# A change to a kernel

A Trainium2 kernel in raw Bass. Each change is traced through the code before it is run; then its result is given, and at the end why.

## The inputs

From the reference program:

~~~python
kernel_name = 'mk_gnn_resnorm_d2_gnn_r8_73b5a0'
~~~

The reference program's inputs, by name, type and shape:

~~~text
x: float32 [12500, 128]
src: int32 [200000]
dst: int32 [200000]
L0_gnn_W_heads: float32 [8, 128, 64]
L0_gnn_a_heads: float32 [8, 128]
L0_gnn_gamma_h: float32 [8, 64]
L0_gnn_beta_h: float32 [8, 64]
L0_gnn_W_out: float32 [512, 128]
L0_gnn_a_out: float32 [256]
L0_gnn_gamma_o: float32 [128]
L0_gnn_beta_o: float32 [128]
L0_gnn_W_res: float32 [128, 128]
L0_gnn_b_res: float32 [128]
L1_gnn_Wl0: float32 [128, 128]
L1_gnn_Wr0: float32 [128, 128]
L1_gnn_b0: float32 [128]
L1_gnn_g0: float32 [128]
L1_gnn_be0: float32 [128]
L1_gnn_rm0: float32 [128]
L1_gnn_rv0: float32 [128]
L1_gnn_Wl1: float32 [128, 128]
L1_gnn_Wr1: float32 [128, 128]
L1_gnn_b1: float32 [128]
L1_gnn_g1: float32 [128]
L1_gnn_be1: float32 [128]
L1_gnn_rm1: float32 [128]
L1_gnn_rv1: float32 [128]
~~~

## The kernel

This version passes the check below. Parts that the changes do not touch are left out, as marked.

~~~python
from contextlib import ExitStack
import numpy as np
import concourse.bass as bass
from concourse import mybir
F32 = mybir.dt.float32
I32 = mybir.dt.int32
I16 = mybir.dt.int16
BF16 = mybir.dt.bfloat16
ALU = mybir.AluOpType
ACT = mybir.ActivationFunctionType
AX = mybir.AxisListType.X
ds = bass.ds
N = 12500
E = 200000
D = 128
H = 8
DH = 64
NP_ = 125
NT = N // NP_
TC = 4
CH = TC * NP_
NC = N // CH
EP = 125
ET = E // EP
TH = 8
# ... lines 26 to 28 left out
WIN = 22
NS = 5
SN = N // NS
NV = NS + 1
WHOLE = NS
SW = SN + WIN
NW = N + WIN
HP = H // 2
# ... lines 37 to 41 left out
SLOPE = 0.2
BN_EPS = 1e-5
LN_EPS = 1e-5
DEN_EPS = 1e-10
TINY = 1.2e-38
BIG = 1e30
class Links:
    def __init__(self, eng, sem, base=0):
        self.eng, self.sem, self.base, self.k = eng, sem, base, 0
    def __call__(self, ins):
        self.k += 1
        ins.then_inc(self.sem, 1)
        self.eng.wait_ge(self.sem, self.base + self.k)
def by_chunk(eng, *stages):
    with eng.Fori(0, NC // 2) as i:
        for stage in stages:
            for u in range(2):
                stage(i * 2, u)
    for stage in stages[:len(stages) * (NC % 2)]:
        stage(NC - 1, 0)
def gnn_kernel(nc, x, src_t, dst_t, dst, W_heads, a_heads, gamma_h, beta_h, W_out, a_out, gamma_o, beta_o,
               W_res, b_res, Wl0, Wr0, b0, g0, be0, rm0, rv0, Wl1, Wr1, b1, g1, be1, rm1, rv1, out):
    ctx = ExitStack()
    with ctx:
        def sb(name, shape, dt=F32):
            return ctx.enter_context(nc.sbuf_tensor(name, shape, dt))
        def psb(name, shape):
            return ctx.enter_context(nc.psum_tensor(name, shape, F32))
        def part(buf, p, at, *dims):
            n = int(np.prod(dims))
            names = "abc"[:len(dims)]
            v = buf[0:p, at:at + n]
            if len(dims) == 1:
                return v
            return v.rearrange(f"p ({' '.join(names)}) -> p {' '.join(names)}", **dict(zip(names, dims)))
        def sem(name):
            return ctx.enter_context(nc.semaphore(name))
        def dram(name, shape, dt=F32):
            return nc.dram_tensor(name, shape, dt).ap()
        t_gat0 = dram("t_gat0", (N, ROW0))
        t_gat1 = dram("t_gat1", (N, ROW1))
        t_sage0 = dram("t_sage0", (N, D))
# ... lines 84 to 97 stand in the diff
        basef = sb("basef", [EP, NV, NPAIR], I16)
        basei = acc[0:EP, 2048:2048 + NV * NPAIR].bitcast(I32)
# ... lines 100 to 115 left out
        smax = sb("smax", [EP, TH, H])
# ... lines 117 to 120 left out
        ident = sb("ident", [128, 128])
        identb = sb("identb", [128, 128], BF16)
# ... lines 123 to 129 stand in the diff
        wa = sb("wa", [128, 2 * H])
        prod = acc[:, 0:HP * D]
        woa = sb("woa", [128, HP, D + 2])
        wob = part(acc, 128, 16768, HP, D + 2)
# ... lines 134 to 142 left out
        brow = sb("brow", [1, D + 2])
        bres = sb("bres", [1, D])
        w_a = sb("w_a", [128, D])
        w_b = sb("w_b", [128, D])
        stg = sb("stg", [128, 2, CH])
        vrow = stg[:, :, :].rearrange("p u n -> p (u n)")[:, 0:5 * D].rearrange("p (i n) -> p i n", i=5)
# ... lines 149 to 157 stand in the diff
        nres = part(acc, NP_, 5120, NT, K0)
        nw3 = acc[0:NP_, 7168:7168 + NT * 3 * K0 // 2].bitcast(BF16).rearrange("p (t k) -> p t k", t=NT)
# ... lines 160 to 172 left out
        xt = part(acc, NP_, 12544, 2, TC, D)
        ht = part(acc, NP_, 12544 + 2 * TC * D, 2, TC, D)
        zt = part(acc, NP_, 12544 + 4 * TC * D, 2, TC, D)
        rowb = part(acc, NP_, 12544 + 4 * TC * D, 2, TC, ROW0)
# ... lines 177 to 189 stand in the diff
        cst = sem("cst")
        cst_l = sem("cst_l")
        alone = sem("alone")
        phase = sem("phase")
        sp_in = sem("sp_in")
# ... lines 195 to 203 left out
        mx_diag = sem("mx_diag")
        mx_bc = sem("mx_bc")
# ... lines 206 to 212 stand in the diff
        idx_in = [sem(f"idx_in{i}") for i in range(2)]
        rows_in = [sem(f"rows_in{i}") for i in range(2)]
# ... lines 215 to 228 left out
        fl_ps = sem("fl_ps")
        fl_sb = sem("fl_sb")
# ... lines 231 to 246 stand in the diff
        ENGINES = 5
        def phase_end(eng, k):
            eng.drain().then_inc(phase, 1)
            eng.wait_ge(phase, ENGINES * k)
        def node_ranges(eng, spec, run, after=None):
# ... lines 252 to 278 left out
        def value(eng, reg, most=MAX_HALVES):
# ... lines 280 to 309 left out
            def store(e, u):
                eng.wait_ge(S["row"], e + (u + 1 + primed))
                eng.dma_start(rows_of(table, e + u), src[:, u, :, 0:width]).then_inc(S[f"out{u}"], 16)
            def stored(e, u):
                eng.wait_ge(S[f"out{u}"], e * 8 + 16)
                eng.sem_inc(S["stored"], 1)
            by_chunk(eng, store, stored)
        @block.gpsimd
        def _(eng):
# ... lines 319 to 322 left out
            eng.memset(ones[:, :], 1.0).then_inc(cst, 1)
            eng.memset(zeros[:, :], 0.0).then_inc(cst, 1)
            link(eng.memset(ident[:, :], 0.0))
            link(eng.memset(sel[:, :, :], 0.0))
            eng.affine_select(out=ident[:, :], in_=ident[:, :], compare_op=ALU.not_equal, fill=1.0, base=0,
# ... lines 328 to 335 stand in the diff
                     allow_small_or_imprecise_dtypes=True).then_inc(cst, 1)
            eng.iota(pidx[:, 1:2], pattern=[[0, 1]], base=SB, channel_multiplier=-1,
                     allow_small_or_imprecise_dtypes=True).then_inc(cst, 1)
            eng.sem_inc(adx_ready, 2)
            eng.sem_inc(sums_ps, 2 * PAIRS)
            eng.sem_inc(sums_used, 2 * PAIRS)
            eng.sem_inc(rhs_ready, PAIRS)
# ... lines 343 to 349 stand in the diff
            pool_store(eng, n_x, 0, rowb, t_gat0, ROW0)
            phase_end(eng, 2)
# ... lines 352 to 371 left out
        def sp_pass(eng, spec, regs, bases):
# ... lines 373 to 377 left out
            def run(s0, v, lo, hi, w0):
# ... lines 379 to 402 left out
                for half in range(2):
# ... lines 404 to 411 stand in the diff
                    eng.dma_start(y1_d[p, :, ds(s * SN + ck * CH, CH)], stg[:, u, :]).then_inc(fl_out[u], 16)
                    for k in ([i - 1] if i else []) + ([i] if i == NCHUNK - 1 else []):
                        eng.wait_ge(fl_out[k % 2], s * (16 * NCHUNK // 2) + 16 * (k // 2 + 1))
                        eng.sem_inc(fl_free, 1)
            node_ranges(eng, spec, run, after)
        def sp_node(eng, S, first, second=None):
            def load(e, u):
                eng.wait_ge(S["stored"], e + (u + 1))
                eng.dma_start(xt[:, u, :, :], rows_of(first, e + u)).then_inc(S[f"in{u}"], 16)
                if second is not None:
                    eng.dma_start(ht[:, u, :, :], rows_of(second, e + u)).then_inc(S[f"in{u}"], 16)
            by_chunk(eng, load)
        def chunk(src, at):
            return src[:, :, ds(at, CH)].rearrange("c p n -> p c n")
        @block.sync
        def _(eng):
# ... lines 428 to 433 left out
            def load(dst_, src_, **kw):
                eng.dma_start(dst_, src_, **kw).then_inc(sp_in, 16)
                n_in[0] += 1
            def store(dst_, src_):
                eng.dma_start(dst_, src_).then_inc(sp_out, 16)
                n_out[0] += 1
# ... lines 440 to 460 left out
            eng.wait_ge(sp_in, 16 * n_in[0])
            phase_end(eng, 1)
# ... lines 463 to 505 stand in the diff
            phase_end(eng, 8)
            sp_pass(eng, S0, regs, bases)
            phase_end(eng, 9)
            def sage_weights(Wl, Wr, vectors):
# ... lines 510 to 513 left out
                eng.wait_ge(sp_in, 16 * n_in[0])
# ... lines 515 to 522 left out
            sp_node(eng, n_fin[2], t_sage0, t_sage1)
# ... lines 524 to 530 stand in the diff
            def front(blk, half, first):
                f = count(eng, nf, MAX_HALVES)
                eng.wait_ge(oht_ps, f)
                eng.activation(oht[:, :, :], p_oht[0:3 * WIN, :, 0:EP], ACT.Copy).then_inc(oht_sb, 1)
            def main(blk, half, next_front):
                m = count(eng, nm, MAX_HALVES)
                eng.wait_ge(exp_arg, m)
                eng.activation(wgt[:, half, :, 0:h], s_d[:, :, 0:h], ACT.Exp).then_inc(wgt_ready, 1)
                next_front()
            def after(s):
                for i in range(NCHUNK):
                    u = i % 2
                    eng.wait_ge(fl_ps, s * NCHUNK + (i + 1))
# ... lines 544 to 558 stand in the diff
                cols = acc[:, ds((e + u) * CH, CH)]
                if affine:
                    ins = eng.activation(aT[:, u, :], cols, ACT.Identity, bias=shf[:, 0:1], scale=scl[:, 0:1])
                else:
                    ins = eng.activation(aT[:, u, :], cols, ACT.Copy)
                ins.then_inc(S["acp"], 1)
                eng.wait_ge(S["xps"], e + (u + 1))
                eng.activation(xT[:, u, :], psc[:, u, 0:CH], ACT.Copy).then_inc(S["xsb"], 1)
# ... lines 567 to 574 left out
        def _(eng):
            nf, nm, nxt = (eng.alloc_register(f"{n}_act") for n in ("nf", "nm", "nxt"))
            eng.reg_mov(nf, 0)
# ... lines 578 to 617 stand in the diff
            phase_end(eng, 11)
# ... lines 619 to 624 left out
        def pe_pass(eng, spec, regs):
# ... lines 626 to 685 left out
            def run(s0, v, lo, hi, w0):
# ... lines 687 to 691 left out
                for q in range(PAIRS):
# ... lines 693 to 704 stand in the diff
                eng.wait_ge(S["xsb"], e + (u + 1))
                for t in range(TC):
# ... lines 707 to 713 stand in the diff
                eng.wait_ge(S["xsb"], e + (u + 3))
# ... lines 715 to 722 stand in the diff
        @block.tensor
        def _(eng):
# ... lines 725 to 728 left out
            eng.wait_ge(cst, 8)
            eng.wait_ge(cand_ready, 1)
            eng.transpose(p_den[0:NCAND, 0:SB], cand[:, :], ident[0:SB, 0:SB]).then_inc(cand_t, 1)
            eng.wait_ge(lh_col, 1)
            eng.matmul(p_adx[0:1, 0:NCAND], ccol[:, 0:1], ident[0:NCAND, 0:NCAND], start=True, stop=True).then_inc(lh_row, 1)
            phase_end(eng, 1)
# ... lines 735 to 759 stand in the diff
                last = eng.matmul(p_den[0:1, 0:D + 2], shf[:, p:p + 1], woa[:, p, :], start=(p == 0), stop=(p == HP - 1))
# ... lines 761 to 768 stand in the diff
                    for p in range(HP):
# ... lines 770 to 807 stand in the diff
                self.eng, self.sem, self.reg, self.k = eng, sem_, reg, 0
                self.base = eng.snap(reg, min_val=0, max_val=16 * MAX_HALVES)
            def __call__(self, ins):
                self.k += 1
                ins.then_inc(self.sem, 1)
                self.eng.wait_ge(self.sem, self.base + self.k)
            def end(self):
                self.eng.reg_add(self.reg, self.reg, self.k)
        def dve_pass(eng, spec, regs, bases):
# ... lines 817 to 821 left out
            def run(s0, v, lo, hi, w0):
# ... lines 823 to 883 left out
                def add_sums(half, before=None):
                    kk = count(eng, nk, MAX_HALVES)
                    link = DynLinks(eng, dve_w, nl)
                    for q in range(PAIRS):
                        if before:
                            before(q)
                        at = eng.snap(bases[q], min_val=0, max_val=spec["cols"])
# ... lines 891 to 897 stand in the diff
                        link(eng.tensor_tensor(a, a, sums(q, h).rearrange("p (h j) -> p h j", h=h), ALU.add))
                        eng.sem_inc(sums_used, 1)
# ... lines 900 to 907 left out
            def after(s):
# ... lines 909 to 911 left out
                eng.sem_inc(rng_done, 1)
                for i in range(NCHUNK):
                    p, ck = i % HP, i // HP
# ... lines 915 to 922 stand in the diff
        def _(eng):
            regs = [eng.alloc_register(f"{n}_dve") for n in ("nb", "nf", "nm", "nk", "nxt", "nl")]
            bases = [eng.alloc_register(f"base_dve{q}") for q in range(PAIRS)]
            for r in regs:
# ... lines 927 to 946 stand in the diff
                    link(eng.tensor_copy(nw3[:, :, r * k:(r + 1) * k], rest))
                    if r < 2:
                        link(tt(nres[:, :, 0:k], rest, nw3[:, :, r * k:(r + 1) * k], ALU.subtract))
                        rest = nres[:, :, 0:k]
                eng.sem_inc(win_ready, 1)
# ... lines 952 to 1009 left out
            def score_rows(e, u):
                eng.wait_ge(S[f"in{u}"], e * 8 + 16)
                eng.tensor_copy(rowb[:, u, :, 0:D], xt[:, u, :, :])
                eng.wait_ge(S["mps"], e + (u + 3))
                sc = psa[0:NP_, u, 0:TC * 2 * H].rearrange("p (t k) -> p t k", t=TC)
                eng.tensor_copy(rowb[:, u, :, D:D + H], sc[:, :, 0:H]).then_inc(S["row"], 1)
# ... lines 1016 to 1052 stand in the diff
            def inverse_sqrt(out_, var, eps, k):
                link(ts(out_, var, eps, None, ALU.add))
                eng.sem_inc(sqrt_arg, 1)
# ... lines 1056 to 1067 left out
            eng.sem_inc(bn_ready, 1)
            eng.wait_ge(bias_ps, 1)
# ... lines 1070 to 1084 stand in the diff
            link(eng.memset(smax[:, :, :], -BIG))
            link(eng.memset(s1col[:, :], float(N)))
# ... lines 1087 to 1094 stand in the diff
                cols = acc[:, ds((e + u) * CH, CH)]
# ... lines 1096 to 1114 stand in the diff
                    own(last)
                    eng.sem_inc(alone, 1)
                    for t in range(TC):
                        last = eng.bn_aggr(lnmv[:, u, t, :], lnst[:, u, t, :])
                    own(last)
                    own(ts(lnr[:, u, :], lnmv[:, u, :, 1], LN_EPS, None, ALU.add))
                    eng.sem_inc(S["var"], 1)
                def scale(e, u):
                    own = Links(eng, S["own_b"], (e + u) * 2)
                    eng.wait_ge(S["std"], e + (u + 1))
                    own(eng.reciprocal(lnr[:, u, :], lnr[:, u, :]))
                    for t in range(TC):
                        z = zt[:, u, t, :]
                        last = ts(z, z, lnmv[:, u, t, 0:1], lnr[:, u, t:t + 1], ALU.subtract, ALU.mult)
# ... lines 1129 to 1156 stand in the diff
                inverse_sqrt(rv_, rv_, BN_EPS, k)
                link(tt(g_, g_, rv_, ALU.mult))
                link(tt(w_a[:, :], w_a[:, :], g_, ALU.mult))
                link(tt(w_b[:, :], w_b[:, :], g_, ALU.mult))
# ... lines 1161 to 1187 stand in the diff
    from concourse.bass_utils import run_bass_kernel_spmd
    def by_tile(a):
# ... lines 1190 to 1211 left out
~~~

## The check

Each version is built for the chip and then run in the instruction-level simulator with its race detector on. The run must end, and the outputs must be finite and agree with the reference within bounds. A version can fail by a data race, a semaphore race, a deadlock, NaN or inf, wrong values, a read of memory that it has not written, or a refusal by the build. The simulator fills memory that was never written with NaN and refuses most reads of bytes that still belong to an earlier tile.

## Change 1, to the kernel above

~~~diff
--- before.py
+++ after.py
@@ -84,14 +84,14 @@
         t_sage1 = dram("t_sage1", (N, D))
         win0_d = dram("win0_d", (3, NW, K0), BF16)
         win1_d = dram("win1_d", (3, NW, K1), BF16)
-        dsc0_d = dram("dsc0_d", (H, N))
-        dsc1_d = dram("dsc1_d", (1, N))
-        den0_d = dram("den0_d", (H, N))
+        bnd0_d = dram("bnd0_d", (NP_, NT * H))
+        bnd1_d = dram("bnd1_d", (NP_, NT))
         y1_d = dram("y1_d", (HP, D, N))
         base_d = dram("base_d", (NV, NPAIR), I32)
         baser_d = dram("baser_d", (NV, NPAIR), I32)
         acc = sb("acc", [128, H * SW])
-        den = sb("den", [H, NW])
+        den = sb("den", [3 * H, NW])
+        recT = den[:, :].bitcast(BF16)
         acc8 = acc[:, :].rearrange("p (h n) -> p h n", h=H)
         dstf = sb("dstf", [EP, ET], I16)
         dsti = acc[0:EP, 0:ET].bitcast(I32)
@@ -123,7 +123,10 @@
         iota_w = sb("iota_w", [EP, WIN])
         ones = sb("ones", [128, CH])
         zeros = sb("zeros", [128, 128])
-        sel = sb("sel", [H, HP, 128])
+        sel = part(acc, 3 * H, 17800, HP, 128)
+        selb = sb("selb", [3 * H, HP, 128], BF16)
+        onesb = sb("onesb", [3, 128], BF16)
+        rcnt = sb("rcnt", [NP_, NT])
         w_sb = acc[:, 14400:14400 + H * DH].rearrange("p (h j) -> p h j", h=H)
         wz = sb("wz", [128, H, 128])
         a_bc = acc[:, 16384:16384 + 2 * H * DH].rearrange("p (h j) -> p h j", h=H)
@@ -149,9 +152,7 @@
         col1 = sb("col1", [128, 2 * H])
         amax = sb("amax", [128, H])
         a8 = sb("a8", [H, 1])
-        m8 = sb("m8", [H, 1])
         t8 = sb("t8", [H, H])
-        big8 = sb("big8", [H, 128])
         nsc = part(acc, NP_, 0, NT, 2 * H)
         nwin = part(acc, NP_, 2048, NT, K0)
         nlr = part(acc, NP_, 4096, NT, H)
@@ -177,13 +178,17 @@
         xT = part(acc, 128, 16768, 2, CH)
         aT = part(acc, 128, 16768 + 2 * CH, 2, CH)
         y1 = part(acc, 128, 8192, 2, HP, CH)
-        d8, q8, e8, r8 = (part(acc, H, 12544 + 2 * CH * i, 2, CH) for i in range(4))
+        dslot = part(acc, H, 12544, 2, CH)
+        bnode, dnode, rest = (part(acc, NP_, at, NT * H) for at in (13600, 18488, 15700))
+        rparts = acc[0:NP_, 17288:17288 + NT * 3 * H // 2].bitcast(BF16).rearrange("p (t k) -> p t k", t=NT)
+        rslot = acc[0:NP_, 16600:16600 + TC * 3 * H].bitcast(BF16).rearrange("p (u t k) -> p u t k", u=2, t=TC)
         lnst = sb("lnst", [NP_, 2, TC, 6])
         lnmv = sb("lnmv", [NP_, 2, TC, 2])
         lnr = sb("lnr", [NP_, 2, TC])
         psa = psb("psa", [128, 4, 512])
         psc = psb("psc", [128, 4, 512])
         p_oht = psc[:, 0, :].bitcast(BF16).rearrange("p (t n) -> p t n", t=TH)
+        p_turn = [psc[:, u, :].bitcast(BF16).rearrange("p (t n) -> p t n", t=2 * TC) for u in range(2)]
         p_adx = psc[:, 1, :]
         p_den = psc[:, 2, :]
         p_dens = (psc[:, 2, :], psc[:, 3, :])
@@ -206,7 +211,6 @@
         win_ready = sem("win_ready")
         sqrt_arg = sem("sqrt_arg")
         sqrt_done = sem("sqrt_done")
-        m_ready = sem("m_ready")
         bn_ready = sem("bn_ready")
         bias_ps = sem("bias_ps")
         bias_sb = sem("bias_sb")
@@ -231,16 +235,15 @@
         fl_out = [sem(f"fl_out{i}") for i in range(2)]
         fl_free = sem("fl_free")
         rng_done = sem("rng_done")
-        den_out = sem("den_out")
         def phase_sems(name, plain, primed=()):
             S = {k: sem(f"{name}_{k}") for k in tuple(plain) + tuple(primed)}
             S["primed"] = [S[k] for k in primed]
             return S
-        n_x = phase_sems("n_x", ("in0", "in1", "xps", "row", "out0", "out1"), ("xsb", "mps", "msb", "asb", "stored"))
-        n_bn = phase_sems("n_bn", ("in0", "in1", "add", "bound", "expd", "rec", "bc", "row", "stat", "own", "out0", "out1"))
-        n_msg = phase_sems("n_msg", ("in0", "in1", "out0", "out1"), ("mps", "row", "msb", "dsb", "used", "stored"))
-        n_gn = phase_sems("n_gn", ("in0", "in1", "add", "bound", "expd", "rec", "bc", "own"), ("row",))
-        n_c = [phase_sems(f"n_c{k}", ("rec", "bc", "own")) for k in range(2)]
+        n_x = phase_sems("n_x", ("in0", "in1", "xps", "row", "out0", "out1"), ("xsb", "mps", "msb", "stored"))
+        n_bn = phase_sems("n_bn", ("in0", "in1", "bc"), ("row", "stat"))
+        n_msg = phase_sems("n_msg", ("in0", "in1", "bc", "out0", "out1"), ("nrm", "mps", "row", "msb", "stored"))
+        n_gn = phase_sems("n_gn", ("bc",), ("row",))
+        n_den = [phase_sems(f"n_d{k}", ("cp", "dif", "ex", "parts", "rs"), ("ps", "dn", "tps", "rt")) for k in range(3)]
         n_fin = [phase_sems(f"n_f{k}", ("in0", "in1", "xps", "acp", "var", "std", "row", "own_a", "own_b", "out0", "out1"),
                             ("xsb", "mps", "msb", "stored")) for k in range(3)]
         block = ctx.enter_context(nc.Block())
@@ -328,8 +331,12 @@
                               pattern=[[-1, 128]], channel_multiplier=1).then_inc(cst, 1)
             for r in range(2):
                 v = sel[:, :, r * DH:(r + 1) * DH]
-                eng.affine_select(out=v, in_=v, compare_op=ALU.not_equal, fill=1.0, base=-r,
-                                  pattern=[[-2, HP], [0, DH]], channel_multiplier=1).then_inc(cst, 1)
+                for k in range(3):
+                    ins = eng.affine_select(out=v, in_=v, compare_op=ALU.not_equal, fill=1.0, base=-H * k - r,
+                                            pattern=[[-2, HP], [0, DH]], channel_multiplier=1)
+                    if k < 2:
+                        link(ins)
+                ins.then_inc(cst, 1)
             eng.iota(iota_w[:, :], pattern=[[1, WIN]], base=0, channel_multiplier=0,
                      allow_small_or_imprecise_dtypes=True).then_inc(cst, 1)
             eng.iota(pidx[:, 0:1], pattern=[[0, 1]], base=1, channel_multiplier=1,
@@ -343,7 +350,7 @@
             eng.sem_inc(den_ps, 1)
             eng.sem_inc(fl_sb, 2)
             eng.sem_inc(fl_free, 2)
-            for S in (n_x, n_bn, n_msg, n_gn, *n_fin):
+            for S in (n_x, n_bn, n_msg, n_gn, *n_den, *n_fin):
                 for s_ in S["primed"]:
                     eng.sem_inc(s_, 2)
             phase_end(eng, 1)
@@ -404,8 +411,6 @@
                     eng.wait_ge(idx_in[half], value(eng, ni) * 16)
                 eng.sem_inc(alone, 1)
             def after(s):
-                eng.wait_ge(rng_done, s + 1)
-                eng.dma_start(den0_d[:, ds(s * SN, SN)], den[:, 0:SN]).then_inc(den_out, 16)
                 for i in range(NCHUNK):
                     p, ck, u = i % HP, i // HP, i % 2
                     eng.wait_ge(fl_sb, s * NCHUNK + (i + 1 + 2))
@@ -463,43 +468,31 @@
             sp_node(eng, n_x, x)
             eng.wait_ge(win_ready, 1)
             store_windows(win0_d, K0)
-            eng.wait_ge(n_x["asb"], NC + 2)
-            store(dsc0_d, den[:, 0:N])
+            store(bnd0_d, bnode)
             eng.wait_ge(sp_out, 16 * n_out[0])
             phase_end(eng, 2)
             sp_pass(eng, G0, regs, bases)
-            eng.wait_ge(den_out, 16 * NS)
             phase_end(eng, 3)
-            S = n_bn
+            load(bnode[:, :], bnd0_d)
             def load_chunk(e, u):
-                eng.dma_start(y1[:, u, :, :], chunk(y1_d, (e + u) * CH)).then_inc(S[f"in{u}"], 16)
-                eng.dma_start(d8[:, u, :], den0_d[:, ds((e + u) * CH, CH)]).then_inc(S[f"in{u}"], 16)
-                eng.dma_start(q8[:, u, :], dsc0_d[:, ds((e + u) * CH, CH)]).then_inc(S[f"in{u}"], 16)
-            def store_chunk(e, u):
-                eng.wait_ge(S["row"], e + (u + 1))
-                eng.dma_start(chunk(y1_d, (e + u) * CH), y1[:, u, :, :]).then_inc(S[f"out{u}"], 16)
-            def chunk_free(e, u):
-                eng.wait_ge(S["stat"], e + (u + 1))
-                eng.wait_ge(S[f"out{u}"], e * 8 + 16)
-                eng.sem_inc(alone, 1)
-            by_chunk(eng, load_chunk, store_chunk, chunk_free)
+                eng.wait_ge(n_bn["stat"], e + (u + 1))
+                eng.dma_start(y1[:, u, :, :], chunk(y1_d, (e + u) * CH)).then_inc(n_bn[f"in{u}"], 16)
+            by_chunk(eng, load_chunk)
+            eng.wait_ge(sp_in, 16 * n_in[0])
             phase_end(eng, 4)
             def load_again(e, u):
-                eng.wait_ge(n_msg["used"], e + (u + 1))
+                eng.wait_ge(n_msg["mps"], e + (u + 1))
                 eng.dma_start(y1[:, u, :, :], chunk(y1_d, (e + u) * CH)).then_inc(n_msg[f"in{u}"], 16)
             by_chunk(eng, load_again)
             eng.wait_ge(win_ready, 2)
             store_windows(win1_d, K1)
-            store(dsc1_d, den[0:1, 0:N])
+            store(bnd1_d, bnode[:, 0:NT])
             eng.wait_ge(sp_out, 16 * n_out[0])
             phase_end(eng, 5)
             sp_pass(eng, G1, regs, bases)
             phase_end(eng, 6)
+            load(bnode[:, 0:NT], bnd1_d)
             load(w_a[:, :], W_res)
-            def load_scores(e, u):
-                eng.wait_ge(n_gn["row"], e + (u + 1))
-                eng.dma_start(q8[0:1, u, :], dsc1_d[:, ds((e + u) * CH, CH)]).then_inc(n_gn[f"in{u}"], 16)
-            by_chunk(eng, load_scores)
             eng.wait_ge(sp_in, 16 * n_in[0])
             phase_end(eng, 7)
             sp_node(eng, n_fin[0], x)
@@ -524,7 +517,9 @@
             phase_end(eng, 14)
         LOADS_1 = 16 * 11
         LOADS_T = 16 * 13
-        LOADS_10 = LOADS_T + 16 + 16 * 7
+        LOADS_4 = LOADS_T + 16
+        LOADS_7 = LOADS_4 + 16 * 2
+        LOADS_10 = LOADS_7 + 16 * 7
         LOADS_13 = LOADS_10 + 16 * 7
         def act_pass(eng, spec, nf, nm, nxt):
             h = spec["heads"]
@@ -544,15 +539,24 @@
                     eng.wait_ge(fl_free, s * NCHUNK + (i + 1))
                     eng.activation(stg[:, u, :], psa[:, u, 0:CH], ACT.Copy).then_inc(fl_sb, 1)
             node_ranges(eng, spec, lambda s0, v, lo, hi, w0: halves(eng, lo, hi, nxt, front, main), after)
-        def act_bound(eng, S, h, loads):
-            eng.wait_ge(m_ready, 1 if h == H else 2)
-            def add(e, u):
-                eng.wait_ge(S[f"in{u}"], e * (8 * loads) + 16 * loads)
-                eng.activation(e8[0:h, u, :], q8[0:h, u, :], ACT.Identity, bias=a8[0:h, 0:1]).then_inc(S["add"], 1)
-            def exponential(e, u):
-                eng.wait_ge(S["bound"], e + (u + 1))
-                eng.activation(e8[0:h, u, :], r8[0:h, u, :], ACT.Exp, bias=m8[0:h, 0:1], scale=-1.0).then_inc(S["expd"], 1)
-            by_chunk(eng, add, exponential)
+        def act_den(eng, S, h):
+            def copy(e, u):
+                eng.wait_ge(S["ps"], e + (u + 1))
+                eng.activation(dslot[0:h, u, :], den[0:h, ds((e + u) * CH, CH)], ACT.Copy).then_inc(S["cp"], 1)
+            by_chunk(eng, copy)
+        def act_reciprocals(eng, S, h):
+            eng.wait_ge(S["dif"], 1)
+            eng.activation(rest[:, 0:NT * h], rest[:, 0:NT * h], ACT.Exp, scale=-1.0).then_inc(S["ex"], 1)
+            eng.wait_ge(S["parts"], 1)
+            def chunk_parts(e, u):
+                eng.wait_ge(S["tps"], e + (u + 1))
+                eng.activation(rslot[:, u, :, 0:3 * h], rparts[:, ds((e + u) * TC, TC), 0:3 * h],
+                               ACT.Copy).then_inc(S["rs"], 1)
+            def turned(e, u):
+                eng.wait_ge(S["tps"], e + (u + 3))
+                eng.activation(recT[0:3 * h, ds((e + u) * CH, CH)].rearrange("p (t n) -> p t n", t=TC),
+                               p_turn[u][0:3 * h, 0:TC, 0:NP_], ACT.Copy).then_inc(S["rt"], 1)
+            by_chunk(eng, chunk_parts, turned)
         def act_node(eng, S, affine, norm):
             def copies(e, u):
                 eng.wait_ge(S["mps"], e + (u + 1))
@@ -578,40 +582,43 @@
             eng.reg_mov(nm, 0)
             eng.wait_ge(cst, 8)
             eng.activation(identb[:, :], ident[:, :], ACT.Copy)
+            eng.activation(selb[:, :, :], sel[:, :, :], ACT.Copy)
+            eng.activation(onesb[:, :], ones[0:3, 0:128], ACT.Copy)
             phase_end(eng, 1)
             S = n_x
             def copy_x(e, u):
                 eng.wait_ge(S["mps"], e + (u + 1))
                 eng.wait_ge(S["xps"], e + (u + 1))
                 eng.activation(xT[:, u, :], psc[:, u, 0:CH], ACT.Copy).then_inc(S["xsb"], 1)
-            def copy_scores(e, u):
-                eng.wait_ge(S["mps"], e + (u + 3))
-                eng.activation(den[:, ds((e + u) * CH, CH)], psc[0:H, 2 + u, 0:CH], ACT.Copy).then_inc(S["asb"], 1)
-            by_chunk(eng, copy_x, copy_scores)
+            by_chunk(eng, copy_x)
             phase_end(eng, 2)
             act_pass(eng, G0, nf, nm, nxt)
             phase_end(eng, 3)
-            act_bound(eng, n_bn, H, 3)
+            act_den(eng, n_den[0], H)
+            act_reciprocals(eng, n_den[0], H)
             act_sqrt(eng, scl[:, :], 1)
             phase_end(eng, 4)
             S = n_msg
             def copy_rows(e, u):
                 eng.wait_ge(S["mps"], e + (u + 3))
                 eng.wait_ge(S["stored"], e + (u + 1))
-                eng.wait_ge(S["msb"], e + (u + 1))
-                eng.activation(rowb[:, u, :, 0:D + 2].rearrange("p (a b) k -> p a b k", a=2),
-                               psa[0:NP_, 2 * u:2 * u + 2, 0:2 * (D + 2)].rearrange("p a (b k) -> p a b k", b=2),
-                               ACT.Copy).then_inc(S["row"], 1)
+                products = psa[0:NP_, 2 * u:2 * u + 2, 0:2 * (D + 2)].rearrange("p a (b k) -> p a b k", b=2)
+                eng.activation(nsc[:, ds((e + u) * TC, TC), 0:2].rearrange("p (a b) k -> p a b k", a=2),
+                               products[:, :, :, D:D + 2], ACT.Copy).then_inc(S["msb"], 1)
+                eng.activation(rowb[:, u, :, 0:D + 1].rearrange("p (a b) k -> p a b k", a=2),
+                               products[:, :, :, 0:D + 1], ACT.Copy).then_inc(S["row"], 1)
             by_chunk(eng, copy_rows)
             phase_end(eng, 5)
             act_pass(eng, G1, nf, nm, nxt)
             phase_end(eng, 6)
-            act_bound(eng, n_gn, 1, 1)
+            act_den(eng, n_den[1], 1)
+            act_reciprocals(eng, n_den[1], 1)
             act_sqrt(eng, scl[:, 0:1], 2)
             phase_end(eng, 7)
             act_node(eng, n_fin[0], True, True)
             phase_end(eng, 8)
             phase_end(eng, 9)
+            act_den(eng, n_den[2], 1)
             act_sqrt(eng, vrow[:, 4, :], 3)
             phase_end(eng, 10)
             act_node(eng, n_fin[1], False, False)
@@ -693,12 +700,31 @@
                     eng.matmul(sums(q, h), zeros[:, :], ones[:, 0:h * WIN], start=True, stop=True).then_inc(sums_ps, 1)
                 halves(eng, lo, hi, nxt, front, main)
             node_ranges(eng, spec, run, after)
-        def pe_max(eng, h, k, spread):
+        def pe_max(eng, h, k):
             eng.wait_ge(mx_part, k)
             eng.transpose(p_den[0:h, 0:EP], col1[0:EP, 0:h], ident[0:EP, 0:EP]).then_inc(mx_t, 1)
-            if spread:
-                eng.wait_ge(mx_diag, spread)
-                eng.matmul(p_adx[:, 0:h], ones[0:h, 0:128], t8[0:h, 0:h], start=True, stop=True).then_inc(mx_bc, 1)
+            eng.wait_ge(mx_diag, k)
+            eng.matmul(p_adx[:, 0:h], ones[0:h, 0:128], t8[0:h, 0:h], start=True, stop=True).then_inc(mx_bc, 1)
+        def pe_den(eng, S, h):
+            def turn(e, u):
+                eng.wait_ge(S["dn"], e + (u + 1))
+                eng.wait_ge(S["cp"], e + (u + 1))
+                eng.sem_inc(alone, 1)
+                for t in range(TC):
+                    last = eng.transpose(psa[0:NP_, u, t * h:(t + 1) * h], dslot[0:h, u, t * NP_:(t + 1) * NP_],
+                                         ident[0:h, 0:h])
+                last.then_inc(S["ps"], 1)
+            by_chunk(eng, turn)
+        def pe_reciprocals(eng, S, h):
+            def turn(e, u):
+                eng.wait_ge(S["rt"], e + (u + 1))
+                eng.wait_ge(S["rs"], e + (u + 1))
+                for t in range(TC):
+                    last = eng.transpose(p_turn[u][0:3 * h, t, 0:NP_], rslot[:, u, t, 0:3 * h], identb[0:NP_, 0:NP_])
+                last.then_inc(S["tps"], 1)
+            by_chunk(eng, turn)
+            eng.wait_ge(S["rt"], NC + 2)
+            eng.sem_inc(alone, 1)
         def pe_transpose(eng, S, tile, loads):
             def stage(e, u):
                 eng.wait_ge(S[f"in{u}"], e * (8 * loads) + 16 * loads)
@@ -707,7 +733,7 @@
                     last = eng.transpose(psc[:, u, t * NP_:(t + 1) * NP_], tile[:, u, t, :], ident[0:NP_, 0:NP_])
                 last.then_inc(S["xps"], 1)
             return stage
-        def pe_node(eng, S, tile, loads, left_w, right_w, bias):
+        def pe_node(eng, S, tile, loads, left_w, right_w, bias, split):
             def products(e, u):
                 eng.wait_ge(S["msb"], e + (u + 1))
                 eng.wait_ge(S["acp"], e + (u + 1))
@@ -715,8 +741,9 @@
                 for t in range(TC):
                     o = psa[0:NP_, u, t * D:(t + 1) * D]
                     cols = slice(t * NP_, (t + 1) * NP_)
-                    eng.matmul(o, aT[:, u, cols], left_w, start=True, stop=False)
-                    eng.matmul(o, xT[:, u, cols], right_w, start=False, stop=False)
+                    left_o = psa[0:NP_, 2 + u, t * D:(t + 1) * D] if split else o
+                    eng.matmul(left_o, aT[:, u, cols], left_w, start=True, stop=split)
+                    eng.matmul(o, xT[:, u, cols], right_w, start=split, stop=False)
                     last = eng.matmul(o, ones[0:1, 0:NP_], bias, start=False, stop=True)
                 last.then_inc(S["mps"], 1)
             by_chunk(eng, pe_transpose(eng, S, tile, loads), products)
@@ -735,25 +762,28 @@
             S = n_x
             def node_scores(e, u):
                 eng.wait_ge(S["msb"], e + (u + 1))
-                eng.wait_ge(S["asb"], e + (u + 1))
                 eng.wait_ge(S["xsb"], e + (u + 3))
                 for t in range(TC):
-                    eng.matmul(psa[0:NP_, u, t * 2 * H:(t + 1) * 2 * H], xT[:, u, t * NP_:(t + 1) * NP_], wa[:, :],
-                               start=True, stop=True)
-                eng.matmul(psc[0:H, 2 + u, 0:CH], wa[:, H:2 * H], xT[:, u, :], start=True, stop=True).then_inc(S["mps"], 1)
+                    last = eng.matmul(psa[0:NP_, u, t * 2 * H:(t + 1) * 2 * H], xT[:, u, t * NP_:(t + 1) * NP_],
+                                      wa[:, :], start=True, stop=True)
+                last.then_inc(S["mps"], 1)
             by_chunk(eng, pe_transpose(eng, S, xt, 1), node_scores)
-            eng.wait_ge(S["asb"], NC + 2)
-            pe_max(eng, H, 1, 1)
+            eng.wait_ge(S["xsb"], NC + 2)
+            pe_max(eng, H, 1)
             phase_end(eng, 2)
             pe_pass(eng, G0, regs)
             phase_end(eng, 3)
-            pe_max(eng, H, 2, 0)
-            S = n_bn
+            pe_max(eng, H, 2)
+            pe_den(eng, n_den[0], H)
+            pe_reciprocals(eng, n_den[0], H)
+            def spread_chunk(banks, e, u):
+                for p in range(HP):
+                    last = eng.matmul(banks[:, p, 0:CH], selb[:, p, :], recT[:, ds((e + u) * CH, CH)],
+                                      start=True, stop=True)
+                return last
             def spread_heads(e, u):
-                eng.wait_ge(S["rec"], e + (u + 1))
-                for p in range(HP):
-                    last = eng.matmul((psa, psc)[u][:, p, 0:CH], sel[:, p, :], r8[:, u, :], start=True, stop=True)
-                last.then_inc(S["bc"], 1)
+                eng.wait_ge(n_bn["row"], e + (u + 1))
+                spread_chunk((psa, psc)[u], e, u).then_inc(n_bn["bc"], 1)
             by_chunk(eng, spread_heads)
             eng.wait_ge(bn_ready, 1)
             for p in range(HP):
@@ -761,8 +791,11 @@
             last.then_inc(bias_ps, 1)
             phase_end(eng, 4)
             S = n_msg
+            def spread_again(e, u):
+                eng.wait_ge(S["nrm"], e + (u + 2))
+                spread_chunk(psc, e, u).then_inc(S["bc"], 1)
             def messages(e, u):
-                eng.wait_ge(S[f"in{u}"], e * 8 + 16)
+                eng.wait_ge(S["nrm"], e + (u + 3))
                 eng.wait_ge(S["row"], e + (u + 1))
                 for t in range(TC):
                     o = psa[0:NP_, 2 * u + t // 2, (t % 2) * (D + 2):(t % 2 + 1) * (D + 2)]
@@ -770,38 +803,32 @@
                         eng.matmul(o, y1[:, u, p, t * NP_:(t + 1) * NP_], wob[:, p, :], start=(p == 0), stop=False)
                     last = eng.matmul(o, ones[0:1, 0:NP_], brow[:, :], start=False, stop=True)
                 last.then_inc(S["mps"], 1)
-                eng.wait_ge(S["dsb"], e + (u + 1))
-                o = psc[0:1, u, 0:CH]
-                for p in range(HP):
-                    eng.matmul(o, wob[:, p, D + 1:D + 2], y1[:, u, p, :], start=(p == 0), stop=False)
-                eng.matmul(o, brow[:, D + 1:D + 2], ones[0:1, 0:CH], start=False, stop=True).then_inc(S["used"], 1)
-            by_chunk(eng, messages)
-            eng.wait_ge(S["dsb"], NC + 2)
-            pe_max(eng, 1, 3, 2)
+            by_chunk(eng, spread_again, messages)
+            pe_max(eng, 1, 3)
             phase_end(eng, 5)
             pe_pass(eng, G1, regs)
             phase_end(eng, 6)
-            pe_max(eng, 1, 4, 0)
-            def spread_row(S):
-                def spread(e, u):
-                    eng.wait_ge(S["rec"], e + (u + 1))
-                    eng.matmul(psa[:, u, 0:CH], ones[0:1, 0:128], r8[0:1, u, :], start=True, stop=True).then_inc(S["bc"], 1)
-                by_chunk(eng, spread)
-            spread_row(n_gn)
+            pe_max(eng, 1, 4)
+            pe_den(eng, n_den[1], 1)
+            pe_reciprocals(eng, n_den[1], 1)
+            def spread_row(e, u):
+                eng.wait_ge(n_gn["row"], e + (u + 1))
+                eng.matmul(psa[:, u, 0:CH], onesb[:, :], recT[0:3, ds((e + u) * CH, CH)],
+                           start=True, stop=True).then_inc(n_gn["bc"], 1)
+            by_chunk(eng, spread_row)
             phase_end(eng, 7)
-            pe_node(eng, n_fin[0], xt, 1, ident[:, :], w_a[:, :], bres[:, :])
+            pe_node(eng, n_fin[0], xt, 1, ident[:, :], w_a[:, :], bres[:, :], False)
             phase_end(eng, 8)
             pe_pass(eng, S0, regs)
             phase_end(eng, 9)
-            spread_row(n_c[0])
+            pe_den(eng, n_den[2], 1)
             phase_end(eng, 10)
-            pe_node(eng, n_fin[1], xt, 1, w_a[:, :], w_b[:, :], brow[:, 0:D])
+            pe_node(eng, n_fin[1], xt, 1, w_a[:, :], w_b[:, :], brow[:, 0:D], True)
             phase_end(eng, 11)
             pe_pass(eng, S1, regs)
             phase_end(eng, 12)
-            spread_row(n_c[1])
             phase_end(eng, 13)
-            pe_node(eng, n_fin[2], ht, 2, w_a[:, :], w_b[:, :], brow[:, 0:D])
+            pe_node(eng, n_fin[2], ht, 2, w_a[:, :], w_b[:, :], brow[:, 0:D], True)
             phase_end(eng, 14)
         class DynLinks:
             def __init__(self, eng, sem_, reg):
@@ -891,7 +918,7 @@
                         a = acc_v[:, :, ds(at, WIN)]
                         eng.wait_ge(sums_ps, kk * PAIRS + (q + 1 + PAIRS))
                         if spec["count"]:
-                            dn = den[0:h, ds(at, WIN)]
+                            dn = den[0:h, ds(at + s0, WIN)]
                             eng.tensor_tensor(dn, dn, p_dens[half][0:h, q * WIN:(q + 1) * WIN],
                                               ALU.add).then_inc(dve_w, 1)
                             link.k += 1
@@ -915,8 +942,7 @@
                     eng.wait_ge(fl_ps, s * NCHUNK + (i + 1))
                     end = SW if ck == NFC - 1 else (ck + 1) * CH
                     link(eng.memset(acc8[:, 2 * p:2 * p + 2, ck * CH:end], 0.0))
-                eng.wait_ge(den_out, s * 16 + 16)
-                link(eng.memset(den[:, 0:SW], 0.0))
+                link(eng.tensor_scalar(den[0:H, ds(s * SN + SN, WIN)], ones[0:H, 0:WIN], 0.0, None, ALU.mult))
                 eng.sem_inc(alone, 1)
             node_ranges(eng, spec, run, after)
         @block.vector
@@ -927,20 +953,19 @@
                 eng.reg_mov(r, 0)
             link = Links(eng, dve_l)
             ts, tt = eng.tensor_scalar, eng.tensor_tensor
-            def dve_max(h, src, k, spread):
+            def dve_max(h, src, k):
                 eng.tensor_reduce(col1[0:EP, 0:h], src.rearrange("p m h -> p h m"), axis=AX, op=ALU.max).then_inc(mx_part, 1)
                 eng.wait_ge(mx_t, k)
-                top = a8 if spread else m8
-                link(eng.tensor_reduce(top[0:h, :], p_den[0:h, 0:EP], axis=AX, op=ALU.max))
-                if spread:
-                    ts(t8[0:h, 0:h], ident[0:h, 0:h], a8[0:h, 0:1], None, ALU.mult).then_inc(mx_diag, 1)
-                    eng.wait_ge(mx_bc, spread)
-                    link(eng.tensor_copy(amax[:, 0:h], p_adx[:, 0:h]))
+                link(eng.tensor_reduce(a8[0:h, :], p_den[0:h, 0:EP], axis=AX, op=ALU.max))
+                ts(t8[0:h, 0:h], ident[0:h, 0:h], a8[0:h, 0:1], None, ALU.mult).then_inc(mx_diag, 1)
+                eng.wait_ge(mx_bc, k)
+                link(eng.tensor_copy(amax[:, 0:h], p_adx[:, 0:h]))
             def window_rows(h):
                 sc, k = nsc[:, :, h:2 * h], 2 * h + 1
                 link(tt(nlr[:, :, 0:h], sc, amax[0:NP_, 0:h].unsqueeze(1).to_broadcast([NP_, NT, h]), ALU.add))
                 link(eng.scalar_tensor_tensor(nwin[:, :, h:2 * h], nlr[:, :, 0:h], SLOPE, nlr[:, :, 0:h], ALU.mult, ALU.max))
                 link(eng.tensor_copy(nwin[:, :, 0:h], sc))
+                link(eng.tensor_copy(bnode[:, 0:NT * h].rearrange("p (t h) -> p t h", h=h), nwin[:, :, h:2 * h]))
                 link(eng.memset(nwin[:, :, 2 * h:2 * h + 1], 1.0))
                 rest = nwin[:, :, 0:k]
                 for r in range(3):
@@ -1016,37 +1041,54 @@
                 eng.tensor_copy(nsc[:, ds((e + u) * TC, TC), :], sc).then_inc(S["msb"], 1)
             by_chunk(eng, score_rows)
             eng.wait_ge(S["msb"], NC + 2)
-            dve_max(H, nsc[:, :, 0:H], 1, 1)
+            dve_max(H, nsc[:, :, 0:H], 1)
             window_rows(H)
             phase_end(eng, 2)
             clear_sums(True)
             dve_pass(eng, G0, regs, bases)
             phase_end(eng, 3)
-            dve_max(H, smax[:, :, :], 2, 0)
-            eng.sem_inc(m_ready, 1)
-            def reciprocals(S, h, dens):
-                def bound(e, u):
-                    eng.wait_ge(S["add"], e + (u + 1))
-                    a = e8[0:h, u, :]
-                    eng.scalar_tensor_tensor(r8[0:h, u, :], a, SLOPE, a, ALU.mult, ALU.max).then_inc(S["bound"], 1)
-                def inverse(e, u):
-                    own = Links(eng, S["own"], (e + u) * 3)
-                    eng.wait_ge(S["expd"], e + (u + 1))
-                    own(eng.scalar_tensor_tensor(d8[0:h, u, :], e8[0:h, u, :], DEN_EPS, dens(e, u), ALU.mult, ALU.add))
-                    own(ts(d8[0:h, u, :], d8[0:h, u, :], TINY, None, ALU.max))
-                    own(eng.reciprocal(r8[0:h, u, :], d8[0:h, u, :]))
-                    eng.sem_inc(S["rec"], 1)
-                return bound, inverse
+            dve_max(H, smax[:, :, :], 2)
+            def denominators(S, h):
+                def keep(e, u):
+                    eng.wait_ge(S["ps"], e + (u + 3))
+                    ts(dnode[:, ds((e + u) * (TC * h), TC * h)], psa[0:NP_, u, 0:TC * h], 1.0, None,
+                       ALU.mult).then_inc(S["dn"], 1)
+                by_chunk(eng, keep)
+                eng.wait_ge(S["dn"], NC + 2)
+                eng.sem_inc(alone, 1)
+            def reciprocals(S, h, loads):
+                def by_node(buf):
+                    return buf[:, 0:NT * h].rearrange("p (t h) -> p t h", h=h)
+                eng.wait_ge(sp_in, loads)
+                link(tt(by_node(rest), by_node(bnode), amax[0:NP_, 0:h].unsqueeze(1).to_broadcast([NP_, NT, h]),
+                        ALU.subtract))
+                eng.sem_inc(S["dif"], 1)
+                eng.wait_ge(S["ex"], 1)
+                dn = dnode[:, 0:NT * h]
+                link(eng.scalar_tensor_tensor(dn, rest[:, 0:NT * h], DEN_EPS, dn, ALU.mult, ALU.add))
+                link(ts(dn, dn, TINY, None, ALU.max))
+                link(eng.reciprocal(dn, dn))
+                left = by_node(dnode)
+                for r in range(3):
+                    part_r = rparts[:, :, r * h:(r + 1) * h]
+                    link(eng.tensor_copy(part_r, left))
+                    if r < 2:
+                        link(tt(by_node(rest), left, part_r, ALU.subtract))
+                        left = by_node(rest)
+                eng.sem_inc(S["parts"], 1)
+            denominators(n_den[0], H)
+            reciprocals(n_den[0], H, LOADS_4)
             def normalise_heads(e, u):
                 S = n_bn
+                eng.wait_ge(S[f"in{u}"], e * 8 + 16)
                 eng.wait_ge(S["bc"], e + (u + 1))
                 yv = y1[:, u, :, :]
                 tt(yv, yv, (psa, psc)[u][:, :, 0:CH], ALU.mult).then_inc(S["row"], 1)
-                eng.wait_ge(S["row"], e + (u + 1))
+                eng.wait_ge(S["row"], e + (u + 3))
                 for p in range(HP):
                     last = eng.bn_stats(stats[:, p, ds(e + u, 1), :].rearrange("p o k -> p (o k)"), y1[:, u, p, :])
                 last.then_inc(S["stat"], 1)
-            by_chunk(eng, *reciprocals(n_bn, H, lambda e, u: d8[:, u, :]), normalise_heads)
+            by_chunk(eng, normalise_heads)
             eng.drain().then_inc(dve_l, 1)
             link.k += 1
             eng.wait_ge(dve_l, link.k)
@@ -1070,15 +1112,14 @@
             link(eng.tensor_copy(brow[:, :], p_den[0:1, 0:D + 2]))
             phase_end(eng, 4)
             S = n_msg
-            def keep_scores(e, u):
-                eng.wait_ge(S["row"], e + (u + 3))
-                ts(nsc[:, ds((e + u) * TC, TC), 0:2], rowb[:, u, :, D:D + 2], 1.0, None, ALU.mult).then_inc(S["msb"], 1)
-                eng.wait_ge(S["used"], e + (u + 3))
-                ts(den[0:1, ds((e + u) * CH, CH)], psc[0:1, u, 0:CH], 1.0, None, ALU.mult).then_inc(S["dsb"], 1)
-            by_chunk(eng, keep_scores)
+            def normalise_again(e, u):
+                eng.wait_ge(S[f"in{u}"], e * 8 + 16)
+                eng.wait_ge(S["bc"], e + (u + 1))
+                yv = y1[:, u, :, :]
+                tt(yv, yv, psc[:, :, 0:CH], ALU.mult).then_inc(S["nrm"], 1)
+            by_chunk(eng, normalise_again)
             eng.wait_ge(S["msb"], NC + 2)
-            dve_max(1, nsc[:, :, 0:1], 3, 2)
-            eng.wait_ge(S["dsb"], NC + 2)
+            dve_max(1, nsc[:, :, 0:1], 3)
             window_rows(1)
             phase_end(eng, 5)
             clear_sums(True)
@@ -1087,8 +1128,9 @@
             link(eng.memset(roff[:, :], 0.0))
             dve_pass(eng, G1, regs, bases)
             phase_end(eng, 6)
-            dve_max(1, smax[:, :, 0:1], 4, 0)
-            eng.sem_inc(m_ready, 1)
+            dve_max(1, smax[:, :, 0:1], 4)
+            denominators(n_den[1], 1)
+            reciprocals(n_den[1], 1, LOADS_7)
             def normalise(e, u):
                 S = n_gn
                 eng.wait_ge(S["bc"], e + (u + 1))
@@ -1096,19 +1138,27 @@
                 tt(cols, cols, psa[:, u, 0:CH], ALU.mult).then_inc(S["row"], 1)
                 eng.wait_ge(S["row"], e + (u + 3))
                 eng.bn_stats(stats[:, 0, ds(e + u, 1), :].rearrange("p o k -> p (o k)"), cols)
-            by_chunk(eng, *reciprocals(n_gn, 1, lambda e, u: den[0:1, ds((e + u) * CH, CH)]), normalise)
+            by_chunk(eng, normalise)
             eng.drain().then_inc(dve_l, 1)
             link.k += 1
             eng.wait_ge(dve_l, link.k)
             batch_norm(1, go[:, :], bo[:, :], 2)
             phase_end(eng, 7)
-            def layer_norm(S):
+            def product(bank):
+                return psa[0:NP_, bank, 0:TC * D].rearrange("p (t n) -> p t n", t=TC)
+            def means_and_rest(own, e, u):
+                z = zt[:, u, :, :]
+                own(tt(z, product(2 + u), rcnt[:, ds((e + u) * TC, TC)].unsqueeze(2).to_broadcast([NP_, TC, D]), ALU.mult))
+                own(tt(z, z, product(u), ALU.add))
+            def layer_norm(S, split):
                 def centre(e, u):
-                    own = Links(eng, S["own_a"], (e + u) * 4)
+                    own = Links(eng, S["own_a"], (e + u) * (6 if split else 4))
                     eng.wait_ge(S["mps"], e + (u + 3))
                     eng.wait_ge(S["stored"], e + (u + 1))
                     z = zt[:, u, :, :]
-                    own(tt(z, psa[0:NP_, u, 0:TC * D].rearrange("p (t n) -> p t n", t=TC), xt[:, u, :, :], ALU.add))
+                    if split:
+                        means_and_rest(own, e, u)
+                    own(tt(z, z if split else product(u), xt[:, u, :, :], ALU.add))
                     eng.sem_inc(S["msb"], 1)
                     for t in range(TC):
                         last = eng.bn_stats(lnst[:, u, t, :], zt[:, u, t, :])
@@ -1129,28 +1179,12 @@
                     own(last)
                     eng.sem_inc(S["row"], 1)
                 by_chunk(eng, centre, scale)
-            layer_norm(n_fin[0])
+            layer_norm(n_fin[0], False)
             phase_end(eng, 8)
             clear_sums(True)
             link(eng.memset(roff[:, :], 0.0))
             dve_pass(eng, S0, regs, bases)
             phase_end(eng, 9)
-            def neighbour_means(S, first):
-                def inverse(e, u):
-                    own = Links(eng, S["own"], (e + u) * (3 if first else 1))
-                    cnt = den[0:1, ds((e + u) * CH, CH)]
-                    if first:
-                        own(ts(d8[0:1, u, :], cnt, 1.0, None, ALU.max))
-                        own(eng.reciprocal(r8[0:1, u, :], d8[0:1, u, :]))
-                        own(ts(cnt, r8[0:1, u, :], 1.0, None, ALU.mult))
-                    else:
-                        own(ts(r8[0:1, u, :], cnt, 1.0, None, ALU.mult))
-                    eng.sem_inc(S["rec"], 1)
-                def scale(e, u):
-                    eng.wait_ge(S["bc"], e + (u + 1))
-                    cols = acc[:, ds((e + u) * CH, CH)]
-                    tt(cols, cols, psa[:, u, 0:CH], ALU.mult)
-                by_chunk(eng, inverse, scale)
             def fold(loads, k):
                 eng.wait_ge(sp_in, loads)
                 b_, g_, be_, rm_, rv_ = (vrow[:, i, :] for i in range(5))
@@ -1161,27 +1195,28 @@
                 link(tt(b_, b_, rm_, ALU.subtract))
                 link(tt(b_, b_, g_, ALU.mult))
                 link(tt(brow[:, 0:D], b_[0:1, :], be_[0:1, :], ALU.add))
-            neighbour_means(n_c[0], True)
+            denominators(n_den[2], 1)
+            link(ts(rcnt[:, :], dnode[:, 0:NT], 1.0, None, ALU.max))
+            link(eng.reciprocal(rcnt[:, :], rcnt[:, :]))
             fold(LOADS_10, 3)
             phase_end(eng, 10)
             S = n_fin[1]
             def relu(e, u):
                 eng.wait_ge(S["mps"], e + (u + 3))
                 eng.wait_ge(S["stored"], e + (u + 1))
-                ts(zt[:, u, :, :], psa[0:NP_, u, 0:TC * D].rearrange("p (t n) -> p t n", t=TC), 0.0, None,
-                   ALU.max).then_inc(S["row"], 1)
-                eng.wait_ge(S["row"], e + (u + 1))
+                own = Links(eng, S["own_a"], (e + u) * 2)
+                means_and_rest(own, e, u)
                 eng.sem_inc(S["msb"], 1)
+                ts(zt[:, u, :, :], zt[:, u, :, :], 0.0, None, ALU.max).then_inc(S["row"], 1)
             by_chunk(eng, relu)
             phase_end(eng, 11)
             clear_sums(False)
             link(eng.memset(roff[:, :], 0.0))
             dve_pass(eng, S1, regs, bases)
             phase_end(eng, 12)
-            neighbour_means(n_c[1], False)
             fold(LOADS_13, 4)
             phase_end(eng, 13)
-            layer_norm(n_fin[2])
+            layer_norm(n_fin[2], True)
             phase_end(eng, 14)
 def kernel(x, src, dst, **weights):
     import concourse.bacc as bacc
~~~

### Trace

**Step 1. The hunks.**
- DRAM: dsc0/dsc1/den0 go; bnd0_d (125, 800) and bnd1_d (125, 100) come.
- den becomes [24, NW], with a bf16 view recT.
- sel moves into acc; selb, onesb and rcnt are new; m8 and big8 go.
- d8/q8/e8/r8 give way to dslot, bnode, dnode, rest, rparts and rslot in acc. p_turn covers psc banks 0 and 1.
- m_ready, den_out and n_c go; n_den (three sets) comes; n_x, n_bn, n_msg and n_gn change.
- Pool: three affine_selects per r; priming of n_den.
- SP: den stores go, bounds are stored and reloaded, y1 is no longer written back.
- LOADS_4 and LOADS_7 are new.
- ACT: act_den, act_reciprocals, selb/onesb copies, nsc written from PSUM.
- PE: pe_max always broadcasts; pe_den, pe_reciprocals, spread_again; split in pe_node.
- DVE: den indexed by at + s0, edge clear, denominators, reciprocals, normalise_again, means_and_rest.

**Step 2. Do the acc regions collide?** acc has 8 * 2522 = 20176 columns. dslot is 12544..13544, bnode 13600..14400, rest 15700..16500, rslot 16600..16696, wob 16768..17288, rparts 17288..18488, dnode 18488..19288, and y1 8192..12192. All are disjoint. In phase 2 bnode is written beside xt (12544..13568) and rowb (from 14592); ht is unused there, since `sp_node(eng, n_x, x)` has no second source. In phases 7 and 10 the sums occupy columns below NW = 12522, under dslot. dnode crosses aT (17768..18768), but aT is used in phases 8, 11 and 14, on other sides of phase_end. sel (17800..18312) is live only in phase 1, where the visible users w_sb and a_bc end at 17408. Aliases in left-out lines cannot be checked.

**Step 3. sel and cst.** Row p is filled where p - 8k - r - 2q = 0, so p = 8k + 2q + r, which matches rparts columns r*h + head. Selects k = 0 and 1 are linked; k = 2 increments cst. The two r halves touch different columns. cst still totals 8: ones, zeros, two selects, iota_w, two pidx and ident. ACT waits `cst, 8` before copying selb, and `phase_end(eng, 1)` drains it before PE's use in phase 4.

**Step 4. den over the whole node range.** The add is `den[0:h, ds(at + s0, WIN)]`. With cols = SN and s0 up to 10000 the end is 12522 = NW, in bounds. node_ranges, which supplies s0, is left out, as is clear_sums. A window reaching past a range leaves duplicate terms in the next range's first 22 columns; `den[0:H, ds(s * SN + SN, WIN)]` times 0.0 wipes them, reading ones and not den. It is linked, so the next range's adds follow. The last clear covers 12500..12522. Both den_out waits leave together with its DMA. SP's rng_done wait goes, while the increment stays, which blocks nothing.

**Step 5. pe_den, act_den, denominators, chunk by chunk.** ps and dn are primed with 2. Chunk 0: ACT waits ps >= 1, copies, cp = 1; PE waits dn >= 1 and cp >= 1, transposes into psa bank 0, ps = 3; DVE waits ps >= 3, dn = 3. Chunk 2: ACT needs ps >= 3, meaning chunk 0's dslot was read; PE needs dn >= 3, meaning bank 0 was read. Chunk 24: DVE waits 27 and the final wait is NC + 2 = 27. The output is [125, h] in node order t*125 + p, the layout of nsc and bnode.

**Step 6. Can recT overwrite den still to be read?** ACT writes recT only after `S["parts"]`, which DVE raises after all 25 dn, each of which follows cp. All den reads are therefore done.

**Step 7. reciprocals.** bnode is reloaded and DVE waits LOADS_4, one load beyond LOADS_T. LOADS_7 adds bnode and W_res, and LOADS_10 the seven as before. rest = bound - max; Exp with scale -1 gives the former exponent. amax exists because dve_max now broadcasts at every k: mx_diag and mx_bc reach 1, 2, 3, 4 on both sides. All DVE steps are linked, and ex returns from ACT. The three bf16 parts keep nearly fp32 precision.

**Step 8. pe_reciprocals.** tps and rt are primed. ACT fills slot 0 (tps >= 1), rs = 1; PE waits rt >= 1, rs >= 1; tps = 3; `turned` waits 3, rt = 3. Chunk 2 needs tps >= 3 and rt >= 3, both reachable; the last rt is 27. The output is bf16, like its input. A count of 125 is odd: the Trainium skill's PSUM page says a 2-byte transpose then zeroes the half-word after the last element. That is column 125 of a 128-wide slot, never read, and slots start on whole words. p_turn[1] shares psc bank 1 with p_adx, but PE waits for rs, which follows parts and hence the amax copy.

**Step 9. Phase 4 heads.** After rt >= 27, PE writes psa or psc by u; DVE's psa reads precede parts. PE waits row >= c + 1 with row primed 2, which frees chunk c - 2. SP waits stat >= c + 1 before reloading y1[u]; DVE waits in, bc, then row >= c + 3, its own product. DRAM y1 stays raw, so phase 5 must normalise again, and does.

**Step 10. Phase 5, suspected deadlock.** PE order is spread 0, spread 1, messages 0, messages 1. spread 1 waits nrm >= 3, met once DVE does chunk 0 (in0 and bc >= 1). messages 0 waits nrm >= 3 and row >= 1. spread 2 waits nrm >= 4, and SP's load of chunk 2 waits mps >= 3, raised by messages 0. It flows. psc is rewritten only after the previous chunk's nrm.

ACT reads the products twice and only the second read increments row. The Trainium skill describes the ScalarE queue as strict FIFO, and the row read follows the msb read, so bank reuse is ordered. rowb now gets D + 1 columns; ROW1 is left out, while phase 2 writes exactly D + H for ROW0, so D + 1 fits one head. nsc gets both scores, and DVE waits msb NC + 2. recT is untouched in phase 5, as den's writes there are gone.

**Step 11. Split products.** left_o is in bank 2 + u and complete by itself; o starts with xT and adds the bias. Each start clears bits only over finished slices of its bank. DVE reads one PSUM operand per instruction: product(2 + u) with rcnt, then z with product(u). The own_a count is 2 + 1 + 3 = 6, matching `6 if split`; relu's is 2, matching its base. rcnt is written in phase 10 in its own buffer before phases 11 and 14. The bias and right product are not scaled by the count, as the mean requires.

**Step 12. Space and semaphores.** SBUF shrinks: sel loses 2048 bytes and big8 512, while selb, onesb and rcnt take 1024 + 256 + 400. Semaphores change by +27 - 7 - 7 - 6 - 1 - 2 = +4, and the visible phase sets total about 99.

**Step 13. Forecast.** No fault was found. The riskiest new access is recT written over den; `eng.wait_ge(S["parts"], 1)` closes it. The residual risk lies in left-out aliases, s0 and ROW1. The version is expected to pass.

Verdict before the run: it passes the check (chance of passing: 80 in 100).

### Result

The version passed the check.

## Why change 1 passed

A near version failed with a semaphore race:

~~~text
SemaphoreRace: DVE (I-6198) waits for semaphore $104 sp_in >= 240, which can be met by SP (I-1782) (incremented it to 240) and also by SP (I-1783) (incremented it to 256): on hardware the wait may pass after either.
~~~

From that version to this one:

~~~diff
--- before.py
+++ after.py
@@ -519,6 +519,6 @@
         LOADS_T = 16 * 13
         LOADS_4 = LOADS_T + 16
-        LOADS_7 = LOADS_4 + 16
-        LOADS_10 = LOADS_7 + 16 + 16 * 7
+        LOADS_7 = LOADS_4 + 16 * 2
+        LOADS_10 = LOADS_7 + 16 * 7
         LOADS_13 = LOADS_10 + 16 * 7
         def act_pass(eng, spec, nf, nm, nxt):
~~~

The place that could most easily break is the reload of the bounds in phase 7. SP issues `load(bnode[:, 0:NT], bnd1_d)` and then `load(w_a[:, :], W_res)`, both on `sp_in`, with no wait between them. DVE waits for the first inside `reciprocals(n_den[1], 1, LOADS_7)`.

LOADS_T is 16 * 13 = 208 and LOADS_4 is 224. `LOADS_7 = LOADS_4 + 16 * 2` is 256, the total after both loads, so only both together can meet the wait.

The near version had `LOADS_4 + 16` = 240. Its message names that value: SP (I-1782) raised `sp_in` to 240 and SP (I-1783) to 256. Likely these are the bnode load and the W_res load. LOADS_10 is 368 in both versions.

The rule comes from the message, and the Trainium skill's DMA page agrees: two DMAs in flight on one semaphore can fill each other's count. On a chip the near version could read bnode before all of it has landed (not run).

Phase 4's LOADS_4 is safe: bnode is the only `load` there, and SP waits for it before `phase_end(eng, 4)`.

The trace in hindsight. The forecast was right. Step 7 holds the deciding count, "LOADS_7 adds bnode and W_res", but uses it as bookkeeping; it never asks which increments could meet the wait, and step 13 ranks recT as the riskiest access instead.

Step 4 rests on the left-out s0 and column bound. Step 10 takes ROW1 as D + 1 by inference, and step 2 leaves hidden acc aliases open. The pass settles these for the checker only.

Step 10 also relies on ScalarE's FIFO to cover the msb read, since PE waits only on row before reusing the psa banks; the checker accepted it, and no chip run is shown.

To carry over. When a change adds a DMA load to a semaphore shared with other loads, list every load that can be in flight at each wait, and check that the awaited value is the total after all of them, leaving out any load ordered after the wait or after the loads that the wait counts.
